# A change to a kernel

A Trainium2 kernel in Tile for eight cores. Each change is traced through the code before it is run; then its result is given, and at the end why.

## The inputs

From the reference program:

~~~python
kernel_name = 'mk_adj_ffn_d1_adj_r2_b35186'
~~~

The reference program's inputs, by name, type and shape, before any split over the cores:

~~~text
x: bfloat16 [10000, 128]
adj: bfloat16 [10000, 10000]
L0_gnn_item_feat: bfloat16 [10000, 128]
L0_gnn_W_item: bfloat16 [128, 128]
L0_gnn_b_item: bfloat16 [128]
L0_gnn_W_user: bfloat16 [128, 128]
L0_gnn_b_user: bfloat16 [128]
L0_ffn_Wg: bfloat16 [128, 8]
L0_ffn_bg: bfloat16 [8]
L0_ffn_bias: bfloat16 [8]
L0_ffn_W1: bfloat16 [8, 128, 256]
L0_ffn_b1: bfloat16 [8, 256]
L0_ffn_W2: bfloat16 [8, 256, 128]
L0_ffn_b2: bfloat16 [8, 128]
~~~

## The kernel

This version passes the check below.

~~~python
from contextlib import ExitStack
import concourse.tile as tile
from concourse import bass, mybir
from concourse.expressions import smax
from concourse.libnrt import CoreAddress, get_dma_mask_from_physical, logical_to_physical_core_id
BF = mybir.dt.bfloat16
F32 = mybir.dt.float32
U32 = mybir.dt.uint32
ACTF = mybir.ActivationFunctionType
ALU = mybir.AluOpType
POOL = mybir.EngineType.Pool
R = 1264
PRE = 112
QW = 2496
Q3 = 8720
N = 10000
EPS = 1e-5
GROUPS = [[0, 1], [2, 3], [4, 5], [6, 7], [8, 9]]
UNITS = [(0, 10), (10, 10), (20, 10), (30, 10)]
def input_shard_spec():
    return {}
def kernel(tc, ins, outs):
    import numpy as np
    nc = tc.nc
    adj, x, F = ins["adj"], ins["x"], ins["L0_gnn_item_feat"]
    out = outs[0]
    pid = nc.sync.partition_id()
    rowN = nc.sync.snap(pid * R, min_val=0, max_val=7 * R)
    rowP = nc.sync.snap(smax(pid * R - PRE, 0), min_val=0, max_val=7 * R - PRE)
    with ExitStack() as es:
        cpool = es.enter_context(tc.sbuf_pool(name="const", bufs=1))
        apool = es.enter_context(tc.sbuf_pool(name="adjp", bufs=6))
        tpool = es.enter_context(tc.sbuf_pool(name="tp", bufs=6))
        wpool = es.enter_context(tc.sbuf_pool(name="work", bufs=2))
        ps_g = es.enter_context(tc.psum_pool(name="psg", bufs=2))
        ps_h = es.enter_context(tc.psum_pool(name="psh", bufs=2))
        ps_y = es.enter_context(tc.psum_pool(name="psy", bufs=2))
        ps_m = es.enter_context(tc.psum_pool(name="psm", bufs=2))
        def C(shape, dt, name):
            return cpool.tile(shape, dt, name=name)
        id_d = nc.inline_tensor(np.eye(128, dtype=mybir.dt.np(BF)), name="ident_d")
        io_d = nc.inline_tensor(np.tile(np.arange(8, dtype=np.float32), (128, 1)), name="iota_d")
        ident = C([128, 128], BF, "ident")
        iota = C([128, 8], F32, "iota")
        xt = C([128, 10, 128], BF, "xt")
        w2 = C([128, 2, 128], BF, "w2")
        ft = C([128, 40, 260], BF, "ft")
        bi = C([128, 128], BF, "bi")
        bu = C([1, 128], BF, "bu")
        ones = C([1, 128], BF, "ones")
        zer = C([1, 130], BF, "zer")
        brow = C([16, 128], BF, "brow")
        b2 = C([8, 128], BF, "b2")
        wg = C([128, 8], BF, "wg")
        gb2 = C([128, 2, 8], BF, "gb2")
        gb = C([128, 8], F32, "gb")
        W1 = C([128, 8, 256], BF, "W1")
        W2 = C([128, 16, 128], BF, "W2")
        mhalf = C([128, 10], F32, "mhalf")
        nc.gpsimd.memset(mhalf[:], -0.5)
        nc.vector.memset(ft[:, :, 0:2], 1.0)
        nc.vector.memset(ft[:, :, 258:260], 1.0)
        nc.vector.memset(ones[:], 1.0)
        nc.vector.memset(zer[:], 0.0)
        recv = [C([128, 7, len(g) * 128], BF, f"recv{i}") for i, g in enumerate(GROUPS)]
        def urows(t):
            if t < 8:
                return (rowN + (t // 2) * 256 + t % 2, 2, 128)
            return (rowN + 1024, 1, 128) if t == 8 else (rowP, 1, PRE)
        nc.scalar.dma_start(out=ident[:], in_=id_d[:, :])
        nc.scalar.dma_start(out=w2[:, 0, :], in_=ins["L0_gnn_W_item"][:, :])
        nc.scalar.dma_start(out=w2[:, 1, :], in_=ins["L0_gnn_W_user"][:, :])
        def load_f(q):
            b0, nb = UNITS[q]
            for a in range(4):
                n = 9 if (q == 3 and a < 3) else nb
                c0 = a * QW + b0 * 64 if (a < 3 or b0 < 20) else Q3 + (b0 - 20) * 64
                nc.scalar.dma_start(out=ft[32 * a:32 * a + 32, b0:b0 + n, 2:258],
                                    in_=F[c0:c0 + n * 64, :].rearrange("(b i t) d -> i b (t d)", i=32, t=2))
            if b0 == 20:
                nc.gpsimd.memset(ft[96:120, 20, :], 0.0)
        chunks = {}
        def load_chunk(t, c):
            at = apool.tile([128, 4, 1280], BF, name="at")
            r0, step, cnt = urows(t)
            if cnt < 128:
                nc.gpsimd.memset(at[:, 3, :].bitcast(U32), 0)
            for a in range(4):
                n = 1216 if (c == 1 and a < 3) else 1280
                c0 = a * QW + c * 1280 if (a < 3 or c == 0) else Q3
                if t < 9:
                    src = adj[bass.ds(r0, 128, step=step) if step > 1 else bass.ds(r0, 128), c0:c0 + n]
                    nc.sync.dma_start(out=at[32 * a:32 * a + 32, :, 0:n], in_=src.rearrange("(n u) j -> u n j", u=32))
                else:
                    src = adj[bass.ds(r0, 96), c0:c0 + n]
                    nc.sync.dma_start(out=at[32 * a:32 * a + 32, 0:3, 0:n], in_=src.rearrange("(n u) j -> u n j", u=32))
                    nc.sync.dma_start(out=at[32 * a:32 * a + 16, 3, 0:n], in_=adj[bass.ds(r0 + 96, 16), c0:c0 + n])
            chunks[t, c] = at
        load_f(0)
        for k in range(4):
            nc.sync.dma_start(out=xt[:, 2 * k:2 * k + 2, :], in_=x[bass.ds(rowN + 256 * k, 256), :].rearrange("(p j) d -> p j d", j=2))
        load_chunk(0, 0)
        load_f(1)
        nc.sync.dma_start(out=xt[:, 8, :], in_=x[bass.ds(rowN + 1024, 128), :])
        nc.vector.memset(xt[96:128, 9, :], 0.0)
        nc.sync.dma_start(out=xt[0:PRE, 9, :], in_=x[bass.ds(rowP, PRE), :])
        load_chunk(0, 1)
        load_f(2)
        load_f(3)
        nc.gpsimd.dma_start(out=bi[:], in_=ins["L0_gnn_b_item"][None, :].broadcast_to([128, 128]))
        nc.gpsimd.dma_start(out=bu[:], in_=ins["L0_gnn_b_user"][None, :])
        nc.gpsimd.dma_start(out=wg[:], in_=ins["L0_ffn_Wg"][:, :])
        nc.gpsimd.dma_start(out=gb2[:, 0, :], in_=ins["L0_ffn_bg"][None, :].broadcast_to([128, 8]))
        nc.gpsimd.dma_start(out=gb2[:, 1, :], in_=ins["L0_ffn_bias"][None, :].broadcast_to([128, 8]))
        nc.gpsimd.dma_start(out=iota[:], in_=io_d[:, :])
        nc.gpsimd.dma_start(out=brow[:], in_=ins["L0_ffn_b1"][:, :].rearrange("e (c p) -> (e c) p", c=2))
        nc.gpsimd.dma_start(out=b2[:], in_=ins["L0_ffn_b2"][:, :])
        WT = C([128, 2, 128], BF, "WT")
        p = ps_m.tile([128, 2, 128], BF, name="m_ps")
        for i in range(2):
            nc.tensor.transpose(p[:, i, :], w2[:, i, :], ident[:])
        nc.scalar.copy(out=WT[:], in_=p[:])
        b1T = C([128, 16], F32, "b1T")
        xnT = C([128, 10, 128], BF, "xnT")
        def norm_stats(src, js, tag):
            nt = len(js)
            st = wpool.tile([128, nt, 6], F32, name=f"st{tag}")
            mv = wpool.tile([128, nt, 2], F32, name=f"mv{tag}")
            for i, j in enumerate(js):
                nc.vector.bn_stats(out=st[:, i, :], in_=src(j))
            for i in range(nt):
                nc.vector.bn_aggr(out=mv[:, i, :], in_=st[:, i, :])
            rs = wpool.tile([128, nt, 2], F32, name=f"rs{tag}")
            nc.gpsimd.tensor_scalar(out=mv[:, :, 1:2], in0=mv[:, :, 1:2], scalar1=EPS, scalar2=None, op0=ALU.add)
            nc.gpsimd.tensor_tensor(out=rs[:, :, 0:1], in0=mv[:, :, 1:2], in1=mhalf[:, 0:nt].unsqueeze(2), op=ALU.pow)
            nc.vector.scalar_tensor_tensor(out=rs[:, :, 1:2], in0=mv[:, :, 0:1], scalar=-1.0, in1=rs[:, :, 0:1], op0=ALU.mult, op1=ALU.mult)
            return rs
        def normalise(src, js, rs, tag):
            xn = wpool.tile([128, len(js), 128], BF, name=f"xn{tag}")
            for i, j in enumerate(js):
                nc.scalar.activation(out=xn[:, i, :], in_=src(j), func=ACTF.Identity, bias=rs[:, i, 1:2], scale=rs[:, i, 0:1])
            return xn
        def transpose_tiles(xn, n, dst):
            p = ps_m.tile([128, n, 128], BF, name="m_ps")
            for q in range(n):
                nc.tensor.transpose(p[:, q, :], xn[:, q, :], ident[:])
            nc.scalar.copy(out=dst, in_=p[:])
        def ln1_stages():
            st = []
            for js in ([0, 1, 2, 3], [4, 5, 6, 7], [8, 9]):
                d = {}
                def a(js=js, d=d):
                    d["rs"] = norm_stats(lambda j: xt[:, j, :], js, "a")
                    d["xn"] = normalise(lambda j: xt[:, j, :], js, d["rs"], "a")
                def b(js=js, d=d):
                    transpose_tiles(d["xn"], len(js), xnT[:, js[0]:js[-1] + 1, :])
                st += [a, b]
            def c():
                p = ps_m.tile([128, 16], BF, name="m_ps")
                nc.tensor.transpose(p[:], brow[:], ident[0:16, 0:16])
                nc.scalar.copy(out=b1T[:], in_=p[:])
                nc.vector.tensor_add(out=gb[:], in0=gb2[:, 0, :], in1=gb2[:, 1, :])
            return st + [c]
        cc = es.enter_context(tc.collective(replica_groups=[list(range(8))], shared_outs=[r[:] for r in recv], sems=5))
        Ts = {}
        def transposes(t, q):
            at = chunks[t, q // 2]
            T = tpool.tile([128, 10, 4, 64], BF, name="T")
            s = (q % 2) * 640
            nb = 9 if q == 3 else 10
            nc.vector.transpose(T[:, 0:nb].rearrange("p b n u -> p n b u").bitcast(U32),
                                at[:, :, s:s + nb * 64].rearrange("p n (b u) -> p n b u", u=64).bitcast(U32))
            if q == 3:
                nc.vector.transpose(T[96:128, 9].bitcast(U32), at[96:128, :, 1216:1280].bitcast(U32))
            Ts[t, q] = T
        Gs = {}
        def matmuls(t, q):
            T = Ts[t, q]
            if q == 0:
                Gs[t] = ps_g.tile([128, 130], F32, name="G")
                nc.tensor.matmul(Gs[t][:], lhsT=zer[:, 0:128], rhs=zer[:], start=True, stop=False)
            G = Gs[t]
            for b in range(10):
                p0 = 96 if (q == 3 and b == 9) else 0
                v = T[p0:128, b].rearrange("p n (u t) -> p (n u) t", t=2)
                last = q == 3 and b == 9
                nc.tensor.matmul(G[:, 0:129], lhsT=v[:, :, 0], rhs=ft[p0:128, 10 * q + b, 1:130], start=False, stop=False)
                nc.tensor.matmul(G[:, 1:130], lhsT=v[:, :, 1], rhs=ft[p0:128, 10 * q + b, 130:259], start=False, stop=last)
        gsum = {}
        def drain(t):
            gt = wpool.tile([128, 128], BF, name=f"gt{t % 2}")
            nc.scalar.copy(out=gt[:], in_=Gs[t][:, 1:129])
            s = wpool.tile([128, 2], F32, name=f"s{t % 2}")
            nc.vector.tensor_copy(out=s[:], in_=Gs[t][:, 0:130:129])
            nc.gpsimd.tensor_add(out=s[:, 0:1], in0=s[:, 0:1], in1=s[:, 1:2])
            gsum[t] = (gt, s)
        def post_stages(g, final):
            js = GROUPS[g]
            nt = len(js)
            U = nt * 128
            d = {}
            W = wpool.tile
            def p1():
                p = ps_m.tile([128, nt, 128], BF, name="m_ps")
                for i, t in enumerate(js):
                    nc.tensor.transpose(p[:, i, :], gsum[t][0][:], ident[:])
                d["gT"] = W([128, nt, 128], BF, name="gT")
                nc.scalar.copy(out=d["gT"][:], in_=p[:])
            def p2():
                p = ps_m.tile([128, nt, 128], F32, name="m_ps")
                z = W([128, nt, 128], F32, name="z")
                d["x1"] = W([128, nt, 128], F32, name="x1")
                for i, t in enumerate(js):
                    nc.tensor.matmul(p[:, i, :], lhsT=xnT[:, t, :], rhs=WT[:, 1, :], start=True, stop=False)
                    nc.tensor.matmul(p[:, i, :], lhsT=ones[:], rhs=bu[:], start=False, stop=False)
                    nc.tensor.matmul(p[:, i, :], lhsT=d["gT"][:, i, :], rhs=WT[:, 0, :], start=False, stop=True)
                for i, t in enumerate(js):
                    nc.vector.scalar_tensor_tensor(out=z[:, i, :], in0=bi[:], scalar=gsum[t][1][:, 0:1], in1=p[:, i, :], op0=ALU.mult, op1=ALU.add)
                nc.vector.scalar_tensor_tensor(out=d["x1"][:], in0=z[:], scalar=0.0, in1=xt[:, js[0]:js[-1] + 1, :], op0=ALU.max, op1=ALU.add)
            def p3():
                src = lambda i: d["x1"][:, i, :]
                rs = norm_stats(src, list(range(nt)), "b")
                d["xn2"] = normalise(src, list(range(nt)), rs, "b")
            def p4():
                d["xT2"] = W([128, nt, 128], BF, name="xT2")
                transpose_tiles(d["xn2"], nt, d["xT2"][:])
            def p5():
                p = ps_m.tile([128, nt, 8], F32, name="m_ps")
                for i in range(nt):
                    nc.tensor.matmul(p[:, i, :], lhsT=d["xT2"][:, i, :], rhs=wg[:], start=True, stop=True)
                L = W([128, nt, 8], F32, name="L")
                nc.vector.tensor_tensor(out=L[:], in0=p[:], in1=gb[:].unsqueeze(1).broadcast_to([128, nt, 8]), op=ALU.add)
                M8 = d["M8"] = W([128, nt, 8], F32, name="M8")
                I8 = d["I8"] = W([128, nt, 8], U32, name="I8")
                for i in range(nt):
                    nc.vector.max(out=M8[:, i, :], in_=L[:, i, :])
                    nc.vector.max_index(out=I8[:, i, :], in_max=M8[:, i, :], in_values=L[:, i, :])
            def p6():
                M8, I8 = d["M8"], d["I8"]
                ev = nc.vector if final else nc.gpsimd
                ws = W([128, nt, 4], F32, name="ws")
                ev.tensor_sub(out=ws[:, :, 0:1], in0=M8[:, :, 1:2], in1=M8[:, :, 0:1])
                nc.scalar.activation(out=ws[:, :, 3:4], in_=ws[:, :, 0:1], func=ACTF.Sigmoid)
                nc.scalar.activation(out=ws[:, :, 2:3], in_=ws[:, :, 0:1], func=ACTF.Sigmoid, scale=-1.0)
                IF = W([128, nt, 2], F32, name="IF")
                nc.vector.tensor_copy(out=IF[:], in_=I8[:, :, 0:2])
                cb = W([128, 2, nt, 8], F32, name="cb")
                nc.vector.tensor_tensor(out=cb[:], in0=iota[:].unsqueeze(1).unsqueeze(1).broadcast_to([128, 2, nt, 8]),
                                        in1=IF[:].rearrange("p n q -> p q n").unsqueeze(3).broadcast_to([128, 2, nt, 8]), op=ALU.is_equal)
                ev.tensor_tensor(out=cb[:], in0=cb[:], in1=ws[:, :, 2:4].rearrange("p n q -> p q n").unsqueeze(3).broadcast_to([128, 2, nt, 8]), op=ALU.mult)
                c = d["c"] = W([128, nt, 8], F32, name="c")
                ev.tensor_add(out=c[:], in0=cb[:, 0], in1=cb[:, 1])
                d["cbf"] = W([128, nt, 8], BF, name="cbf")
                ev.tensor_copy(out=d["cbf"][:], in_=c[:])
            def p7():
                p = ps_m.tile([8, nt, 128], BF, name="m_ps")
                for i in range(nt):
                    nc.tensor.transpose(p[:, i, :], d["cbf"][:, i, :], ident[:])
                d["cT"] = W([8, nt, 128], BF, name="cT")
                nc.scalar.copy(out=d["cT"][:], in_=p[:])
            def p8():
                p = ps_m.tile([128, nt, 128], F32, name="m_ps")
                for i in range(nt):
                    nc.tensor.matmul(p[:, i, :], lhsT=d["cT"][:, i, :], rhs=b2[:], start=True, stop=True)
                nc.vector.tensor_tensor(out=d["x1"][:], in0=d["x1"][:], in1=p[:], op=ALU.add)
                if not final:
                    d["ys"] = W([128, 8, nt, 128], BF, name="ys")
                d["o"] = W([128, nt, 128], BF, name="o")
            def ex(e):
                def run():
                    if e < 8:
                        ph = ps_h.tile([128, 2, U], F32, name="ph")
                        h = W([128, 2, U], BF, name="h")
                        for k in range(2):
                            nc.tensor.matmul(ph[:, k, :], lhsT=W1[:, e, 128 * k:128 * k + 128], rhs=d["xT2"][:].rearrange("p j u -> p (j u)"), start=True, stop=True)
                        for k in range(2):
                            nc.scalar.activation(out=h[:, k, :], in_=ph[:, k, :], func=ACTF.Relu, bias=b1T[:, 2 * e + k:2 * e + k + 1], scale=1.0)
                        d["h", e] = h
                    if e > 0:
                        f = e - 1
                        h = d["h", f]
                        py = ps_y.tile([128, nt, 128], F32, name="py")
                        for i in range(nt):
                            for k in range(2):
                                nc.tensor.matmul(py[:, i, :], lhsT=h[:, k, 128 * i:128 * i + 128], rhs=W2[:, 2 * f + k, :], start=(k == 0), stop=(k == 1))
                        for i in range(nt):
                            c = d["c"][:, i, f:f + 1]
                            if final:
                                nc.vector.scalar_tensor_tensor(out=(d["o"] if f == 7 else d["x1"])[:, i, :], in0=py[:, i, :], scalar=c,
                                                               in1=d["x1"][:, i, :], op0=ALU.mult, op1=ALU.add)
                            else:
                                nc.scalar.activation(out=d["ys"][:, f, i, :], in_=py[:, i, :], func=ACTF.Copy, scale=c)
                return run
            def fin():
                if not final:
                    ys = d["ys"]
                    for w in (4, 2, 1):
                        nc.gpsimd.tensor_add(out=ys[:, 0:w], in0=ys[:, 0:w], in1=ys[:, w:2 * w])
                    nc.gpsimd.tensor_add(out=d["o"][:], in0=d["x1"][:], in1=ys[:, 0])
            def send():
                o = d["o"]
                for arm in tc.SwitchCoreId([POOL], n=128):
                    r = arm.logical % 8
                    home = arm.logical - r
                    tgt = logical_to_physical_core_id(home, arm.node_id_4)
                    if r:
                        peer = CoreAddress.from_physical(tgt)
                        mask = get_dma_mask_from_physical(arm.pa.phys, tgt)
                        cc.remote_dma(recv[g][:, r - 1, :], o[:].rearrange("p j d -> p (j d)"), remote_sem=cc.sems[g],
                                      pid=peer.pnc, routing_id=peer.rid, dma_engine_mask=mask)
                    else:
                        if g == 0:
                            cc.wait_entry_barrier(synchronizes=[recv[0][:]])
                        total = 0
                        for s in range(1, 8):
                            sp = logical_to_physical_core_id(home + s, arm.node_id_4)
                            total += bin(get_dma_mask_from_physical(sp, tgt)).count("1")
                        cc.wait_inc(cc.sems[g], total, acquire=[recv[g][:]])
                        for s in range(8):
                            src = o if s == 0 else recv[g][:, s - 1, :].rearrange("p (j d) -> p j d", d=128)
                            b = s * R
                            if g < 4:
                                nc.gpsimd.dma_start(out=out[b + 256 * g:b + 256 * g + 256, :].rearrange("(p j) d -> p j d", j=2), in_=src)
                            else:
                                nc.gpsimd.dma_start(out=out[b + 1024:b + 1152, :], in_=src[:, 0, :])
                                if s:
                                    nc.gpsimd.dma_start(out=out[b - PRE:b, :], in_=src[0:PRE, 1, :])
            return [p1, p2, p3, p4, p5, p6, p7, p8] + [ex(e) for e in range(9)] + [fin, send]
        units = [(t, q) for g in GROUPS for t in g for q in range(4)]
        pending = ln1_stages()
        left = 4
        transposes(*units[0])
        loads = [(t, c) for g in GROUPS for t in g for c in range(2)][2:]
        for u, (t, q) in enumerate(units):
            if u % 2 == 0 and loads:
                load_chunk(*loads.pop(0))
            if u == 4:
                nc.scalar.dma_start(out=W1[:], in_=ins["L0_ffn_W1"][:, :, :].rearrange("e d h -> d e h"))
                nc.scalar.dma_start(out=W2[:], in_=ins["L0_ffn_W2"][:, :, :].rearrange("e (c p) d -> p (e c) d", p=128))
            if u + 1 < len(units):
                transposes(*units[u + 1])
            matmuls(t, q)
            n = -(-len(pending) // left) if left > 0 else len(pending)
            for _ in range(n):
                pending.pop(0)()
            left -= 1
            if q == 3:
                drain(t)
                g = next(i for i, js in enumerate(GROUPS) if t in js)
                if t == GROUPS[g][-1]:
                    assert not pending
                    pending = post_stages(g, g == len(GROUPS) - 1)
                    left = 7
        for s in pending:
            s()
~~~

## The check

Each version is built for the chip and then run in the instruction-level simulator with its race detector on. The run must end, and the outputs must be finite and agree with the reference within bounds. A version can fail by a data race, a semaphore race, a deadlock, NaN or inf, wrong values, a read of memory that it has not written, or a refusal by the build. The simulator fills memory that was never written with NaN and refuses most reads of bytes that still belong to an earlier tile. Tile gives a tile its slot at its first write; tiles of one tag take their slots in the order in which the code first writes them, while other ready work may be reordered; a deadlock over slots is found when the kernel is built. The race detector takes semaphore waits and drains, with what follows from them, as order. Queue order serves between TensorE's matmuls and transposes, except in the row-tile case below; on another engine it does not order a compute instruction's write after an earlier compute instruction's read, whatever the distance. It also counts as data races, when nothing orders them, two engines on one PSUM bank and 32-partition quadrant, reads included; two matmuls from different row tiles of one tiling mode into one bank and quadrant; and two Pool instructions in which different Q7 cores both read or both write the same 16 partitions, the cores being counted from each operand's start partition. A wait on an engine's compute instruction covers its earlier compute instructions. Most reads of SBUF or PSUM bytes last written under another tensor's name are refused, padding included.

## Change 1, to the kernel above

~~~diff
--- before.py
+++ after.py
@@ -36,6 +36,7 @@
         ps_h = es.enter_context(tc.psum_pool(name="psh", bufs=2))
         ps_y = es.enter_context(tc.psum_pool(name="psy", bufs=2))
         ps_m = es.enter_context(tc.psum_pool(name="psm", bufs=2))
+        es.enter_context(tc.manual_schedule())
         def C(shape, dt, name):
             return cpool.tile(shape, dt, name=name)
         id_d = nc.inline_tensor(np.eye(128, dtype=mybir.dt.np(BF)), name="ident_d")
@@ -49,19 +50,22 @@
         bu = C([1, 128], BF, "bu")
         ones = C([1, 128], BF, "ones")
         zer = C([1, 130], BF, "zer")
-        brow = C([16, 128], BF, "brow")
+        brow = C([8, 256], BF, "brow")
         b2 = C([8, 128], BF, "b2")
         wg = C([128, 8], BF, "wg")
         gb2 = C([128, 2, 8], BF, "gb2")
         gb = C([128, 8], F32, "gb")
         W1 = C([128, 8, 256], BF, "W1")
-        W2 = C([128, 16, 128], BF, "W2")
+        W2 = C([128, 8, 256], BF, "W2")
+        at9 = [C([128, 4, 1280], BF, f"at9{c}") for c in range(2)]
         mhalf = C([128, 10], F32, "mhalf")
         nc.gpsimd.memset(mhalf[:], -0.5)
         nc.vector.memset(ft[:, :, 0:2], 1.0)
         nc.vector.memset(ft[:, :, 258:260], 1.0)
         nc.vector.memset(ones[:], 1.0)
         nc.vector.memset(zer[:], 0.0)
+        for c in range(2):
+            nc.gpsimd.memset(at9[c][:, 3, :].bitcast(U32), 0)
         recv = [C([128, 7, len(g) * 128], BF, f"recv{i}") for i, g in enumerate(GROUPS)]
         def urows(t):
             if t < 8:
@@ -75,16 +79,14 @@
             for a in range(4):
                 n = 9 if (q == 3 and a < 3) else nb
                 c0 = a * QW + b0 * 64 if (a < 3 or b0 < 20) else Q3 + (b0 - 20) * 64
-                nc.scalar.dma_start(out=ft[32 * a:32 * a + 32, b0:b0 + n, 2:258],
+                nc.sync.dma_start(out=ft[32 * a:32 * a + 32, b0:b0 + n, 2:258],
                                     in_=F[c0:c0 + n * 64, :].rearrange("(b i t) d -> i b (t d)", i=32, t=2))
             if b0 == 20:
                 nc.gpsimd.memset(ft[96:120, 20, :], 0.0)
         chunks = {}
         def load_chunk(t, c):
-            at = apool.tile([128, 4, 1280], BF, name="at")
+            at = apool.tile([128, 4, 1280], BF, name="at") if t < 9 else at9[c]
             r0, step, cnt = urows(t)
-            if cnt < 128:
-                nc.gpsimd.memset(at[:, 3, :].bitcast(U32), 0)
             for a in range(4):
                 n = 1216 if (c == 1 and a < 3) else 1280
                 c0 = a * QW + c * 1280 if (a < 3 or c == 0) else Q3
@@ -113,14 +115,14 @@
         nc.gpsimd.dma_start(out=gb2[:, 0, :], in_=ins["L0_ffn_bg"][None, :].broadcast_to([128, 8]))
         nc.gpsimd.dma_start(out=gb2[:, 1, :], in_=ins["L0_ffn_bias"][None, :].broadcast_to([128, 8]))
         nc.gpsimd.dma_start(out=iota[:], in_=io_d[:, :])
-        nc.gpsimd.dma_start(out=brow[:], in_=ins["L0_ffn_b1"][:, :].rearrange("e (c p) -> (e c) p", c=2))
+        nc.gpsimd.dma_start(out=brow[:], in_=ins["L0_ffn_b1"][:, :])
         nc.gpsimd.dma_start(out=b2[:], in_=ins["L0_ffn_b2"][:, :])
         WT = C([128, 2, 128], BF, "WT")
         p = ps_m.tile([128, 2, 128], BF, name="m_ps")
         for i in range(2):
             nc.tensor.transpose(p[:, i, :], w2[:, i, :], ident[:])
         nc.scalar.copy(out=WT[:], in_=p[:])
-        b1T = C([128, 16], F32, "b1T")
+        b1T = C([128, 2, 8], F32, "b1T")
         xnT = C([128, 10, 128], BF, "xnT")
         def norm_stats(src, js, tag):
             nt = len(js)
@@ -156,8 +158,9 @@
                     transpose_tiles(d["xn"], len(js), xnT[:, js[0]:js[-1] + 1, :])
                 st += [a, b]
             def c():
-                p = ps_m.tile([128, 16], BF, name="m_ps")
-                nc.tensor.transpose(p[:], brow[:], ident[0:16, 0:16])
+                p = ps_m.tile([128, 2, 8], BF, name="m_ps")
+                for k in range(2):
+                    nc.tensor.transpose(p[:, k, :], brow[:, k:256:2], ident[0:8, 0:8])
                 nc.scalar.copy(out=b1T[:], in_=p[:])
                 nc.vector.tensor_add(out=gb[:], in0=gb2[:, 0, :], in1=gb2[:, 1, :])
             return st + [c]
@@ -190,10 +193,43 @@
         def drain(t):
             gt = wpool.tile([128, 128], BF, name=f"gt{t % 2}")
             nc.scalar.copy(out=gt[:], in_=Gs[t][:, 1:129])
-            s = wpool.tile([128, 2], F32, name=f"s{t % 2}")
-            nc.vector.tensor_copy(out=s[:], in_=Gs[t][:, 0:130:129])
-            nc.gpsimd.tensor_add(out=s[:, 0:1], in0=s[:, 0:1], in1=s[:, 1:2])
+            s = wpool.tile([128, 1], F32, name=f"s{t % 2}")
+            nc.vector.reduce_sum(out=s[:], in_=Gs[t][:, 0:130:129], axis=mybir.AxisListType.X)
             gsum[t] = (gt, s)
+        sent = {}
+        def store(g, home, tgt):
+            total = sum(bin(get_dma_mask_from_physical(logical_to_physical_core_id(home[0] + q, home[1]), tgt)).count("1") for q in range(1, 8))
+            cc.wait_inc(cc.sems[g], total, acquire=[recv[g][:]])
+            if g < 4:
+                store_rows(R + 256 * g, 7, 256, recv[g][:])
+            else:
+                v = recv[g][:].rearrange("p s (j d) -> p s j d", j=2)
+                store_rows(R + 1024, 7, 128, v[:, :, 0, :])
+                store_rows(R - PRE, 7, 128, v[0:PRE, :, 1, :])
+        def store_rows(r0, n, w, src):
+            base = out[r0:N, :]
+            dst = bass.AP(base.tensor, base.offset, [[w, src.shape[0]], [R * 128, n], [1, w]])
+            nc.gpsimd.dma_start(out=dst, in_=src)
+        def exchange(g, o):
+            sent[g] = o
+            for arm in tc.SwitchCoreId([POOL], n=128):
+                r = arm.logical % 8
+                home = arm.logical - r
+                tgt = logical_to_physical_core_id(home, arm.node_id_4)
+                if r:
+                    peer = CoreAddress.from_physical(tgt)
+                    mask = get_dma_mask_from_physical(arm.pa.phys, tgt)
+                    cc.remote_dma(recv[g][:, r - 1, :], o[:].rearrange("p j d -> p (j d)"), remote_sem=cc.sems[g],
+                                  pid=peer.pnc, routing_id=peer.rid, dma_engine_mask=mask)
+                else:
+                    if g == 0:
+                        cc.wait_entry_barrier(synchronizes=[recv[0][:]])
+                    if g < 4:
+                        nc.gpsimd.dma_start(out=out[256 * g:256 * g + 256, :].rearrange("(p j) d -> p j d", j=2), in_=o[:])
+                    else:
+                        nc.gpsimd.dma_start(out=out[1024:1152, :], in_=o[:, 0, :])
+                    for q in ([g - 1] if 0 < g < 4 else [3, 4] if g == 4 else []):
+                        store(q, (home, arm.node_id_4), tgt)
         def post_stages(g, final):
             js = GROUPS[g]
             nt = len(js)
@@ -272,9 +308,9 @@
                         ph = ps_h.tile([128, 2, U], F32, name="ph")
                         h = W([128, 2, U], BF, name="h")
                         for k in range(2):
-                            nc.tensor.matmul(ph[:, k, :], lhsT=W1[:, e, 128 * k:128 * k + 128], rhs=d["xT2"][:].rearrange("p j u -> p (j u)"), start=True, stop=True)
+                            nc.tensor.matmul(ph[:, k, :], lhsT=W1[:, e, k:256:2], rhs=d["xT2"][:].rearrange("p j u -> p (j u)"), start=True, stop=True)
                         for k in range(2):
-                            nc.scalar.activation(out=h[:, k, :], in_=ph[:, k, :], func=ACTF.Relu, bias=b1T[:, 2 * e + k:2 * e + k + 1], scale=1.0)
+                            nc.scalar.activation(out=h[:, k, :], in_=ph[:, k, :], func=ACTF.Relu, bias=b1T[:, k, e:e + 1], scale=1.0)
                         d["h", e] = h
                     if e > 0:
                         f = e - 1
@@ -282,7 +318,7 @@
                         py = ps_y.tile([128, nt, 128], F32, name="py")
                         for i in range(nt):
                             for k in range(2):
-                                nc.tensor.matmul(py[:, i, :], lhsT=h[:, k, 128 * i:128 * i + 128], rhs=W2[:, 2 * f + k, :], start=(k == 0), stop=(k == 1))
+                                nc.tensor.matmul(py[:, i, :], lhsT=h[:, k, 128 * i:128 * i + 128], rhs=W2[:, f, 128 * k:128 * k + 128], start=(k == 0), stop=(k == 1))
                         for i in range(nt):
                             c = d["c"][:, i, f:f + 1]
                             if final:
@@ -298,47 +334,22 @@
                         nc.gpsimd.tensor_add(out=ys[:, 0:w], in0=ys[:, 0:w], in1=ys[:, w:2 * w])
                     nc.gpsimd.tensor_add(out=d["o"][:], in0=d["x1"][:], in1=ys[:, 0])
             def send():
-                o = d["o"]
-                for arm in tc.SwitchCoreId([POOL], n=128):
-                    r = arm.logical % 8
-                    home = arm.logical - r
-                    tgt = logical_to_physical_core_id(home, arm.node_id_4)
-                    if r:
-                        peer = CoreAddress.from_physical(tgt)
-                        mask = get_dma_mask_from_physical(arm.pa.phys, tgt)
-                        cc.remote_dma(recv[g][:, r - 1, :], o[:].rearrange("p j d -> p (j d)"), remote_sem=cc.sems[g],
-                                      pid=peer.pnc, routing_id=peer.rid, dma_engine_mask=mask)
-                    else:
-                        if g == 0:
-                            cc.wait_entry_barrier(synchronizes=[recv[0][:]])
-                        total = 0
-                        for s in range(1, 8):
-                            sp = logical_to_physical_core_id(home + s, arm.node_id_4)
-                            total += bin(get_dma_mask_from_physical(sp, tgt)).count("1")
-                        cc.wait_inc(cc.sems[g], total, acquire=[recv[g][:]])
-                        for s in range(8):
-                            src = o if s == 0 else recv[g][:, s - 1, :].rearrange("p (j d) -> p j d", d=128)
-                            b = s * R
-                            if g < 4:
-                                nc.gpsimd.dma_start(out=out[b + 256 * g:b + 256 * g + 256, :].rearrange("(p j) d -> p j d", j=2), in_=src)
-                            else:
-                                nc.gpsimd.dma_start(out=out[b + 1024:b + 1152, :], in_=src[:, 0, :])
-                                if s:
-                                    nc.gpsimd.dma_start(out=out[b - PRE:b, :], in_=src[0:PRE, 1, :])
+                exchange(g, d["o"])
             return [p1, p2, p3, p4, p5, p6, p7, p8] + [ex(e) for e in range(9)] + [fin, send]
         units = [(t, q) for g in GROUPS for t in g for q in range(4)]
         pending = ln1_stages()
         left = 4
         transposes(*units[0])
+        transposes(*units[1])
         loads = [(t, c) for g in GROUPS for t in g for c in range(2)][2:]
         for u, (t, q) in enumerate(units):
             if u % 2 == 0 and loads:
                 load_chunk(*loads.pop(0))
             if u == 4:
-                nc.scalar.dma_start(out=W1[:], in_=ins["L0_ffn_W1"][:, :, :].rearrange("e d h -> d e h"))
-                nc.scalar.dma_start(out=W2[:], in_=ins["L0_ffn_W2"][:, :, :].rearrange("e (c p) d -> p (e c) d", p=128))
-            if u + 1 < len(units):
-                transposes(*units[u + 1])
+                nc.sync.dma_start(out=W1[:], in_=ins["L0_ffn_W1"][:, :, :].rearrange("e d h -> d e h"))
+                nc.sync.dma_start(out=W2[:], in_=ins["L0_ffn_W2"][:, :, :].rearrange("e (p c) d -> p e (c d)", c=2))
+            if u + 2 < len(units):
+                transposes(*units[u + 2])
             matmuls(t, q)
             n = -(-len(pending) // left) if left > 0 else len(pending)
             for _ in range(n):
~~~

### Trace

1. Diff, in order.
 - `manual_schedule()` is entered after the pools.
 - `brow` becomes [8,256] and `W2` [128,8,256]. New constants `at90`/`at91` are [128,4,1280], with row 3 memset once by Pool.
 - `load_f` moves from the scalar to the sync queue.
 - `load_chunk` uses `at9[c]` for t = 9, and its per-load memset goes.
 - `b1` is loaded without a rearrange, and `b1T` becomes [128,2,8].
 - `c()` makes two transposes of stepped columns.
 - `drain` uses `reduce_sum` into a [128,1] `s`.
 - `store`, `store_rows` and `exchange` replace the body of `send`; home's wait for group g moves to the next exchange.
 - `W1` is read with step 2, `b1T` by `[:, k, e]`, `W2` by `[:, f, 128k:...]`.
 - Transposes run two units ahead, and `W1`/`W2` load on sync.

2. Manual order: can a slot be needed before its release in code order? The printed lines do not define `manual_schedule`; the check made here takes each engine's stream in code order.
 - `at`: chunk index i (2t+c) is loaded at u = 2(i-2). With 6 slots it replaces chunk i-6, whose last transpose, of unit 2(i-6)+1, is issued at u = 2i-13. The load is at 2i-4, which is later. First trips: chunks 0 and 1 before the loop, chunks 2..5 at u = 0, 2, 4, 6, chunk 6 at u = 8 after chunk 0 was consumed in the prologue. The last `at` load is index 17 at u = 30; t = 9 comes at u = 32 and 34 and takes no pool slot.
 - Is a chunk loaded before it is transposed? Unit 4t is transposed at u = 4t-2, and its chunk is loaded at u = 4t-4. For c = 1, unit 4t+2 is transposed at u = 4t; the load is at 4t-2. Units 0..3 use the prologue loads.
 - `T`: unit u+2 takes the slot of unit u-4, whose matmuls were written in trip u-4. At most three are live before their matmuls.

3. Other pools.
 - `G` has two banks: t is started after `drain(t-2)`.
 - `h` e takes the slot of e-2, last read in `ex(e-1)`, written earlier.
 - `gt`/`s` of group g are read in `p1`/`p2` during the following group, before group g+2 drains.
 - Pending counts: 7 stages over 4 units; then 19 stages with `left = 7`, taken 3,3,3,3,3,2,2, which is 19 by the seventh of eight units. The assertion holds. No cycle appears.
 - PSUM stays at 2+2+2+2 = 8 banks; `p` of [128,2,8] BF fits one bank.

4. Space. Per-partition bytes:
 - Constants: about 55140 before, plus 20480 for `at9` and 256 for `brow`, about 75900.
 - `at` 61440 and `T` 30720.
 - `work` about 12100 × 2 = 24200.
 - Total about 192200 against about 212992 usable, so roughly 20 KB remain.

5. `at9`: who writes every byte that is read?
 - Row 3 is zeroed over 128 partitions, then the t = 9 loads write rows 0:3 on 32 partitions and row 3 on 16 of each 32. The other 16 keep the zero, under the same name.
 - For c = 1 and a < 3, columns 1216:1280 of rows 0..2 are unwritten. For q = 3, `nb = 9` and s = 640, so the read ends at 1216; the tail read is `at[96:128, :, 1216:1280]`, where a = 3 has n = 1280.
 - Each buffer is loaded once, so a single memset is enough; Tile orders the memset before the DMA over the same bytes.

6. FFN hidden order.
 - `brow[:, k:256:2]` is [8,128]; its transpose gives p[m,k,e] = b1[e, 2m+k].
 - `W1[:, e, k:256:2]` puts hidden 2m+k on output partition m. The bias `b1T[:, k, e:e+1]` agrees.
 - `W2` with "e (p c) d -> p e (c d)" holds hidden 2p+c at column 128c+d, and slice k is hidden 2p+k. The permutation is the same in all three.
 - Legality: the transpose output is bf16 with 8 contiguous elements, starting at byte 0 or 16. The Trainium skill says that 2-byte transposes write pairs as aligned words, and that unit step, even length and 4-byte starts land correctly; this meets all three. K = 8 matches `ident[0:8, 0:8]`. A stationary step of 2 stays in SBUF within a row.

7. `drain`: `Gs[t][:, 0:130:129]` names columns 0 and 129, both written by the zero matmul over [0:130] and by the two ones columns (ft 1 and 258). VectorE may read PSUM, has one tensor input here, and reduces along the free axis; the output is F32 in SBUF. The scalar copy reads the same bank, as could collide, but Tile serialises same-bank pairs of two engines. The removed Pool add took no other wait with it: `p2` reads `gsum[t][1][:, 0:1]`, now written by VectorE.

8. `store_rows` addresses.
 - g < 4: dst is [[256,128],[R·128,7],[1,256]] from row R+256g. Partition p covers rows 2p and 2p+1, slot s is core s+1; the source is [128,7,256]. This equals the old "(p j) d" layout.
 - g = 4: v[:, :, 0, :] is [128,7,128] from row 2288; the last row is 1264+1024+6·1264+127 = 9999, inside N = 10000. v[0:112, :, 1, :] goes from row 1152, giving rows (s+1)R-112 onward.
 - Home writes rows 256g..+256 and 1024..1152 itself. All ranges are disjoint and cover 0..9999.
 - Partitions come from dim 0 of the SBUF source, and later dims stay inside the row.

9. Is every group awaited exactly once? g = 0 stores nothing, g = 1 stores 0, g = 2 stores 1, g = 3 stores 2, g = 4 stores 3 and 4. Each `store` waits `cc.sems[g]` for the sum over q = 1..7 of mask bits, the same total as the removed loop, with `acquire=[recv[g][:]]` before the reads. Semaphores and `recv` buffers are separate per group, so a late wait cannot be met by another group's increments. Peers' sends contain no wait for home's stores, so home waiting for g-1 in exchange g closes no cycle. The entry barrier remains at g = 0 on home.

10. Reuse of `o`: remote DMA and home DMA read it; two slots, rewritten at g+2. Those reads are traced accesses, as they were; deferring the stores affects only `recv`, which is never reused. `sent` is only assigned.

11. Queue moves. `rowN`/`rowP` are used on sync only, and `load_f` has static addresses, so it may sit there. Both queues generate descriptors in hardware, and there is no cast. `W1`/`W2` are issued at u = 4, after a load that needs no reused slot, and are first read in `ex(0)`, after u = 8 begins. Readers wait on the loads' completion through Tile.

12. Weighing: no fault emerges. The riskiest new access is the hand-built output pattern with the deferred read of `recv`; `cc.wait_inc(cc.sems[g], total, acquire=[recv[g][:]])` closes its order, and the row count ending at 9999 closes its bounds. The remaining doubt is the unseen behaviour of `manual_schedule`. The forecast is a pass.

Verdict before the run: it passes the check (chance of passing: 83 in 100).

### Result

The version failed with a data race.

~~~text
concourse.bass_interp.WorkerRaceCondition: Worker process crashed during simulation: 1 (exit code 1), 2 (exit code 1), 3 (exit code 1), 4 (exit code 1), 5 (exit code 1), 6 (exit code 1), 7 (exit code 1), 8 (exit code 1)
Worker 1 raised bass_rust.PsumBankConflict: PSUM bank conflict (core 0): PE WRITE(G_398) and the earlier PE WRITE(G_398) both use PSUM bank 1, partitions 0-31, and nothing orders them: the earlier instruction is PE instruction #192 and engine PE is only synchronized with PE instructions through #190. PSUM collision: two Tensor Engine matmuls from different row tiles (stationary operands at SBUF partitions 0 and 96, tiling mode 32x128) write the same PSUM bank quadrant (partitions 0-127 and 0-127) without ordering. The PE array runs different row tiles of one tiling mode concurrently; on trn2 t [cut]
Prior Instruction I-399 :  PE Matmult out=[dt.float32@G_398_set:[[130, 128], [1, 130]]] in=[dt.bfloat16@zer_130_set:[[130, 1], [1, 130]], dt.bfloat16@zer_130_set:[[130, 1], [1, 128]]] start_tensor_calc=True stop_tensor_calc=False tile_size=(32, 128) tile_position=(0, 0) ldweights=False  layer=timed_kernel
Current Instruction I-490 :  PE Matmult out=[dt.float32@G_398_set:[[130, 128], [1, 129]]] in=[dt.bfloat16@ft_126_set+1008541:[[10400, 32], [1, 129]], dt.bfloat16@T_420_set+248064:[[2560, 32], [2, 128]]] start_tensor_calc=False stop_tensor_calc=False tile_size=(32, 128) tile_position=(96, 0) ldweights=False  layer=timed_kernel
Prior Instruction Traceback:
File "kernel.py", line 353, in kernel
matmuls(t, q)
File "kernel.py", line 184, in matmuls
nc.tensor.matmul(Gs[t][:], lhsT=zer[:, 0:128], rhs=zer[:], start=True, stop=False)
~~~

## Trying a fix

The message sets `I-399`, the zero matmul from `zer` at partition 0, against `I-490`, a tail matmul from `T[96:128]`, on one `G` bank. Both have tile size (32, 128), and TensorE queue order does not order different row tiles.
`T_420` follows the zero matmul and 20 others directly, so no pending stage ran: this is likely t = 1. Its units 4 to 7 have no pending stages, and six `T` slots make the last transposes wait only for matmuls of units 0 and 1. Nothing ties the tail to its own zero matmul; the wait reaches #190, the zero matmul is #192.
The likely trigger is `manual_schedule()`; before it, other TensorE work probably brought a wait between.
A repair must leave one row tile in that mode per bank. A `zer` of 128 partitions uses the full array, as the matmuls between do, and needs no wait. The other short operands, `ones`, `brow` and `cT`, start at partition 0 in other banks.

~~~diff
--- before.py
+++ after.py
@@ -50,5 +50,5 @@
         bu = C([1, 128], BF, "bu")
         ones = C([1, 128], BF, "ones")
-        zer = C([1, 130], BF, "zer")
+        zer = C([128, 130], BF, "zer")
         brow = C([8, 256], BF, "brow")
         b2 = C([8, 128], BF, "b2")
~~~

The zero matmul now contracts over 128 zeroed partitions, so only the tails of q = 3 use a 32-row tile in a `G` bank, all at partition 96. `nc.vector.memset(zer[:], 0.0)` covers the larger tile, and the 260 bytes per partition were reserved already. The product stays zero and `start=True` stays. What weighs against a pass is a fault behind this one, in the later exchanges or the deferred stores, which the run had likely not reached. Chance of passing: 82 in 100.

The patched version passed the check.

The run confirms that the pair of row tiles was the fault and that no other stopped the check; the patched version was not run on a chip. It does not confirm the likely parts, t = 1 and `manual_schedule()` as the trigger. "A repair must leave one row tile" is too strong: a wait between the two would also do. The wider `zer` cures the fault, adds no wait and gives up no part of the change.

## Why change 1 failed

The checker's rule decides: two matmuls from different row tiles of one tiling mode may not write one PSUM bank and quadrant unless something other than queue order separates them. Both matmuls stand in the starting kernel. That kernel passed, so in its scheduled order something separated them, perhaps because the seed was placed earlier; `manual_schedule()` is the likely reason that this was lost. The scheduled order is not printed.

For t = 0 the third `ln1_stages` transpose waits for the copy of the first, which follows the seed; t = 1 has no such stage.

On a chip, 78 full-array matmuls lie between. The Trainium skill's in-order matmul start and completion, with its latencies, leaves no overlap; only the checker objects.

The trace in hindsight. No step visited row tiles. Step 3 took `G` as "two banks: t is started after `drain(t-2)`", which settles the slot but not two matmuls inside one accumulation. Step 2 used code order for slots and chunk loads only and did not ask which cross-engine waits the scheduler's order had supplied. `zer = C([1, 130], BF, "zer")`, `p0 = 96 if (q == 3 and b == 9) else 0` and the stated exception "except across row tiles" gave the pair. Walking PE's waits through units 4 to 7 would have shown nothing ordering it.

Step 9 is wrong in taking `cc.wait_inc` itself for the wait by which home is "waiting for g-1". `cc.wait_inc` by default only declares a coming count and holds no engine; the later read of `recv[g]`, named in `acquire=`, waits. Its conclusion survives, because `store_rows` reads that buffer, and the patched version passes with those lines unchanged.

To carry over. When a change fixes the instruction order of a kernel, list the matmuls with fewer than 128 contraction rows that write one PSUM bank and quadrant from different row tiles of one tiling mode. For each pair, find the wait that still orders it, or give the two no such pair of row tiles.
